# A change to a kernel

A Trainium2 kernel in Tile for eight cores. Each change is traced through the code before it is run; then its result is given, and at the end why.

## The inputs

From the reference program:

~~~python
kernel_name = 'mk_conv_preact_d2_conv_nchw768_9aa759'
~~~

The reference program's inputs, by name, type and shape, before any split over the cores:

~~~text
x: bfloat16 [2, 768, 64, 64]
L0_conv_in_proj_w: bfloat16 [1536, 768]
L0_conv_conv_w: bfloat16 [1536, 1, 3, 3]
L0_conv_conv_b: bfloat16 [1536]
L0_conv_x_proj_w: bfloat16 [56, 1536]
L0_conv_dt_w: bfloat16 [1, 1536, 48]
L0_conv_dt_b: bfloat16 [1, 1536]
L0_conv_A_log: bfloat16 [1, 1536, 4]
L0_conv_D_param: bfloat16 [1, 1536]
L0_conv_ln_g: bfloat16 [1536]
L0_conv_ln_b: bfloat16 [1536]
L0_conv_out_proj_w: bfloat16 [768, 1536]
L1_conv_w1: bfloat16 [2, 32, 24, 96]
L1_conv_b1: bfloat16 [2, 32, 96]
L1_conv_w2: bfloat16 [2, 32, 96, 24]
L1_conv_b2: bfloat16 [2, 32, 24]
~~~

## The kernel

This version passes the check below. Parts that the changes do not touch are left out, as marked.

~~~python
import contextlib
import math
import ml_dtypes
import numpy as np
import concourse.bass as bass
from concourse import mybir
from concourse.kernels.custom_comms import mesh
from concourse.libnrt import PhysicalAddress
from concourse.replica_groups import get_dma_mask_from_physical, logical_to_physical_core_id
F32 = mybir.dt.float32
BF = mybir.dt.bfloat16
ACT = mybir.ActivationFunctionType
OP = mybir.AluOpType
GROUPS = [list(range(8))]
PSUM = bass.MemoryType.PSUM
DRAM = bass.MemoryType.DRAM
NCH = 4
CT = 1024
LAM = 0.01
def input_shard_spec():
    q = ("core_b", "hbm")
    a = ("core_a", "core_b", "hbm")
    return {
        "L0_conv_in_proj_w": (q, None),
        "L0_conv_conv_w": (q, None, None, None),
        "L0_conv_conv_b": (q,),
        "L0_conv_x_proj_w": (None, q),
        "L0_conv_dt_w": (None, q, None),
# ... lines 29 to 34 stand in the diff
        "L1_conv_b2": (None, a, None),
    }
def _routes(arm):
    r = arm.logical % 8
    phys = [logical_to_physical_core_id(arm.logical - r + k, arm.node_id_4) for k in range(8)]
    masks = [get_dma_mask_from_physical(p, phys[0]) for p in phys]
    return r, PhysicalAddress.from_phys(phys[0], node_id=arm.node_id_4), masks
def _send_to_rank0(tc, cc, recv, dst, src, final):
    for arm in tc.SwitchCoreId([mybir.EngineType.Pool, mybir.EngineType.SP]):
        r, to, masks = _routes(arm)
        if r:
# ... lines 46 to 92 left out
def kernel(tc, ins, outs):
# ... lines 94 to 103 left out
    g3b_d = nc.inline_tensor(np.stack([g3[:, cm], g3[:, 48 + cm]], 1).copy(), name="gn2_sum_b")
    idf_d = nc.inline_tensor(np.eye(128, dtype=np.float32), name="ident_f")
    xv = ins["x"].rearrange("b (k p) h w -> p (b k) (h w)", p=128)
    es = contextlib.ExitStack()
    with es:
        per = es.enter_context(tc.tile_pool(name="per", bufs=1))
# ... lines 110 to 113 left out
        idb = T("id")
# ... lines 115 to 121 left out
        oc = per.tile([128, 128], BF, name="oc")
# ... lines 123 to 125 left out
        nc.vector.memset(oc[:], 1.0 / 128.0)
        def l1_weights():
            w1v, w2v, b1v = ins["L1_conv_w1"], ins["L1_conv_w2"], ins["L1_conv_b1"]
            nc.sync.dma_start(out=g3t[:], in_=g3b_d[:, :, :])
            nc.sync.dma_start(out=idf2[:], in_=idf_d[0:96, 0:96])
            b2v = ins["L1_conv_b2"].rearrange("(o a) g c -> o (a g c)", o=1)
            nc.sync.dma_start(out=b2t[:], in_=b2v.to_broadcast([128, 192]))
            for r in range(2):
                for hf in range(2):
                    for g2 in range(2):
                        g = hf * 2 + g2
                        for o in range(2):
                            nc.sync.dma_start(out=W1[r * 64 + g2 * 24:r * 64 + g2 * 24 + 24, hf, o * 192 + g2 * 96:o * 192 + g2 * 96 + 96], in_=w1v[r, g])
                        f0 = r * 192 + g2 * 96
                        for mt in range(3):
                            lo, hi = max(f0, mt * 128), min(f0 + 96, mt * 128 + 128)
                            if lo < hi:
                                nc.sync.dma_start(out=B1b[lo - mt * 128:hi - mt * 128, hf * 3 + mt:hf * 3 + mt + 1], in_=b1v[r, g, lo - f0:hi - f0].unsqueeze(1))
                                for o in range(2):
                                    nc.sync.dma_start(out=W2[lo - mt * 128:hi - mt * 128, hf, mt, o * 48 + g2 * 24:o * 48 + g2 * 24 + 24], in_=w2v[r, g, lo - f0:hi - f0, :])
        def l1_weights2():
            nc.vector.tensor_scalar(W1[64:128, :, 0:192], W1[64:128, :, 0:192], -1.0, None, OP.mult)
            nc.vector.tensor_scalar(W2[64:128, :, 1, 0:48], W2[64:128, :, 1, 0:48], -1.0, None, OP.mult)
            nc.vector.tensor_scalar(W2[:, :, 2, 0:48], W2[:, :, 2, 0:48], -1.0, None, OP.mult)
# ... lines 150 to 152 left out
        def rsqrt(a):
            nc.gpsimd.tensor_scalar(a, a, 1e-5, None, OP.add)
            nc.gpsimd.tensor_tensor(a, a, mh[0:a.shape[0], 0:a.shape[1]], OP.pow)
        def layer0():
            l0 = contextlib.ExitStack()
            with l0:
                wp = l0.enter_context(tc.tile_pool(name="wp", bufs=1))
                psm = l0.enter_context(tc.tile_pool(name="psm", bufs=3, space=PSUM))
                ps1 = l0.enter_context(tc.tile_pool(name="ps1", bufs=1, space=PSUM))
                drp = l0.enter_context(tc.tile_pool(name="drp", bufs=2, space=DRAM))
                a2 = l0.enter_context(tc.tile_pool(name="a2", bufs=2))
                a1 = l0.enter_context(tc.tile_pool(name="a1", bufs=1))
                def mmtile():
                    return psm.tile([128, 512], F32, name="mm")
# ... lines 167 to 174 stand in the diff
                mr = wp.tile([128, 6, 2], F32, name="mr")
                idf = wp.tile([128, 128], F32, name="idf")
                dg = wp.tile([128, 54, 64], BF, name="dg")
                dgD = wp.tile([128, 3, 128], BF, name="dgD")
                car = wp.tile([128, 3, 4], BF, name="car")
                pv = wp.tile([128, 3, 7], BF, name="pv")
                pf = wp.tile([128, 3, 7], F32, name="pf")
                An = wp.tile([128, 3, 4], F32, name="An")
                convw = wp.tile([128, 6, 9], BF, name="convw")
                on = wp.tile([128, 128], BF, name="on")
                nc.gpsimd.memset(car[:], 0.0)
                nc.gpsimd.memset(on[:], 1.0)
                E_ = mybir.EngineType
                ORD = {E_.PE, E_.Activation, E_.DVE, E_.Pool}
                xtiles = {}
                def load_x(c):
                    xb = []
                    for i in range(2):
                        xb.append(a2.tile([128, 6, 512], BF, name="xb"))
                        rb = 2 * c + i
                        nc.sync.dma_start(out=xb[i][:], in_=xv[:, bass.ds(bsel * 6, 6), rb * 512:(rb + 1) * 512])
                    xh = None
                    if c < NCH - 1:
                        xh = a2.tile([128, 6, 64], BF, name="xh")
                        nc.sync.dma_start(out=xh[:], in_=xv[:, bass.ds(bsel * 6, 6), (c + 1) * CT:(c + 1) * CT + 64])
                    return xb, xh
                def in_begin(c):
                    xs = a2.tile([128, 6, 10, 66], BF, name="xs")
                    xtiles[c] = xs
                    nc.gpsimd.memset(xs[:, :, :, 0:1], 0.0)
                    nc.gpsimd.memset(xs[:, :, :, 65:66], 0.0)
                    if c == 0:
                        nc.gpsimd.memset(xs[0:64, :, 0, :], 0.0)
                    if c == NCH - 1:
                        nc.gpsimd.memset(xs[64:128, :, 9, :], 0.0)
                def in_tile(c, t, xb):
                    xs = xtiles[c]
                    p = mmtile()
                    for kt in range(6):
                        for i in range(2):
                            nc.tensor.matmul(p[64 * i:64 * i + 64, :], Wi[:, kt, t * 64:(t + 1) * 64], xb[i][:, kt, :], start=(kt == 0), stop=(kt == 5), tile_position=(0, 64 * i))
                    nc.scalar.activation(xs[:, t, 1:9, 1:65], p[:].rearrange("p (a b) -> p a b", a=8), ACT.Identity, bias=nb[:, t:t + 1])
                def in_halo(c, xh):
                    xs = xtiles[c]
                    p = smtile()
# ... lines 220 to 226 stand in the diff
                    nc.sync.dma_start(out=xs[0:64, a:b, 9, 1:65], in_=xs[64:128, a:b, 1, 1:65])
                    if c > 0:
# ... lines 229 to 259 stand in the diff
                    for t in range(3):
                        for hf in range(2):
                            nc.tensor.matmul(p[64 * hf:64 * hf + 64, :], xpT[:, t, :], u[:, t, hf * 512:(hf + 1) * 512], start=(t == 0), stop=(t == 2), tile_position=(0, 64 * hf))
                    return p
                def gather(p):
                    xp = a1.tile([128, 512], BF, name="xp")
                    nc.vector.tensor_copy(xp[:], p[:])
                    ag = a1.tile([128, 8, 512], BF, name="ag")
                    mesh.tile_mesh_allgather_device(tc, ag[:], xp[:], "R p c -> S p R c", replica_groups=GROUPS)
                    return ag
# ... lines 270 to 277 stand in the diff
                    for bb, lo, hi in ((0, 0, 2048), (1, 1024, 4096), (0, 2048, 4096), (1, 0, 1024)):
                        nc.sync.dma_start(out=xst[:, bb, lo:hi], in_=xcv[bass.ds(pid * 96, 96), bb, lo:hi])
                    gst = st0.tile([96, 96], F32, name="gst")
                    nc.sync.dma_start(out=gst[:], in_=g3_d[:, :])
                    wi = st0.tile([128, 3, 768], BF, name="wi")
                    nc.sync.dma_start(out=wi[:], in_=ins["L0_conv_in_proj_w"].rearrange("(t p) k -> p t k", p=128))
                    nc.sync.dma_start(out=tab[:], in_=tab_d[:, :])
                    for i in range(2):
                        nc.sync.dma_start(out=convw[i * 64:i * 64 + 64], in_=ins["L0_conv_conv_w"].rearrange("(t p) o a b -> p t (o a b)", p=64))
                    x0 = load_x(0)
                    xpw = st0.tile([56, 384], BF, name="xpw")
                    nc.sync.dma_start(out=xpw[:], in_=ins["L0_conv_x_proj_w"][:, :])
                    dtw = st0.tile([128, 3, 48], BF, name="dtw")
                    nc.sync.dma_start(out=dtw[:], in_=ins["L0_conv_dt_w"].rearrange("o (t p) r -> p (o t) r", p=128))
                    nc.sync.dma_start(out=pv[:, :, 0], in_=ins["L0_conv_conv_b"].rearrange("(t p) -> p t", p=128))
                    nc.sync.dma_start(out=pv[:, :, 1], in_=ins["L0_conv_dt_b"].rearrange("o (t p) -> p (o t)", p=128))
                    nc.sync.dma_start(out=pv[:, :, 2], in_=ins["L0_conv_D_param"].rearrange("o (t p) -> p (o t)", p=128))
                    nc.sync.dma_start(out=pv[:, :, 3:7], in_=ins["L0_conv_A_log"].rearrange("o (t p) n -> p (o t) n", p=128))
                    nc.sync.dma_start(out=idf[:], in_=idf_d[:, :])
                    sc = st0.tile([96, 2, 2], F32, name="sc")
                    junk = st0.tile([96, 3072], BF, name="junk")
                    acc = st0.tile([96, 2], F32, name="acc")
                    nc.scalar.activation(junk[:], xst[:, 1, 1024:4096], ACT.Identity, accum_out=acc[:, 0:1])
                    nc.scalar.activation(junk[:], xst[:, 1, 1024:4096], ACT.Square, accum_out=acc[:, 1:2])
                    st = st0.tile([96, 10, 6], F32, name="bst")
# ... lines 303 to 306 left out
                    m2 = st0.tile([96, 2], F32, name="m2")
                    nc.vector.tensor_tensor(m2[:], sc[:, :, 0], sc[:, :, 0], OP.mult)
                    nc.vector.tensor_tensor(sc[:, :, 1], sc[:, :, 1], m2[:], OP.add)
                    nc.vector.tensor_scalar(acc[:], acc[:], 1.0 / 4096.0, None, OP.mult)
                    nc.vector.scalar_tensor_tensor(sc[:, 1, :], sc[:, 1, :], 0.25, acc[:], OP.mult, OP.add)
                    gp = smtile()
                    nc.tensor.matmul(gp[0:96, 0:4], gst[:], sc[:].rearrange("p a b -> p (a b)"), start=True, stop=True)
                    gs = st0.tile([96, 2, 2], F32, name="gs")
                    nc.vector.tensor_scalar(gs[:].rearrange("p a b -> p (a b)"), gp[0:96, 0:4], 4096.0, None, OP.mult)
                    gm = st0.tile([96, 2], F32, name="gm")
                    nc.vector.tensor_tensor(gm[:], gs[:, :, 0], gs[:, :, 0], OP.mult)
                    nc.vector.tensor_tensor(gs[:, :, 1], gs[:, :, 1], gm[:], OP.subtract)
                    rsqrt(gs[:, :, 1])
                    gall = drp.tile([8, 96, 4], F32, name="gall")
# ... lines 321 to 334 stand in the diff
                    wr = st0.tile([128, 6, 384], BF, name="wr")
                    for kt in range(6):
                        p = psm.tile([128, 384], BF, name="mm")
                        for t in range(3):
                            nc.tensor.transpose(p[:, t * 128:(t + 1) * 128], wi[:, t, kt * 128:(kt + 1) * 128], idb)
                        nc.vector.tensor_copy(wr[:, kt, :], p[:])
                    id64 = T("id64")
                    nc.vector.tensor_tensor(dg[:], id64.unsqueeze(1).to_broadcast([128, 54, 64]), convw[:].rearrange("p a b -> p (a b)").unsqueeze(2).to_broadcast([128, 54, 64]), OP.mult)
                    p = psm.tile([128, 3, 56], BF, name="mm")
                    for t in range(3):
                        nc.tensor.transpose(p[:, t, :], xpw[:, t * 128:(t + 1) * 128], idb[0:56, 0:56])
                    nc.gpsimd.memset(xpT[:], 0.0)
                    nc.vector.tensor_copy(xpT[:, :, 0:56], p[:])
                    p = psm.tile([48, 3, 128], BF, name="mm")
                    for t in range(3):
                        nc.tensor.transpose(p[:, t, :], dtw[:, t, :], idb)
                    nc.gpsimd.memset(dtT[:], 0.0)
                    for i in range(2):
                        nc.vector.tensor_copy(dtT[i * 64:i * 64 + 48], p[:])
                    for t in range(3):
# ... lines 355 to 376 stand in the diff
                        nc.vector.tensor_copy(mhl[:, :, 0], mr[:, :, 0])
                        nc.vector.tensor_tensor(mhl[:, :, 1], mr[:, :, 0], mhl[:, :, 0], OP.subtract)
                        nbp = ps1.tile([128, 512], F32, name="yp0")
                        for t in range(6):
                            for kt in range(6):
                                for i in range(2):
                                    nc.tensor.matmul(nbp[64 * i:64 * i + 64, 2 * t:2 * t + 2], Wi[:, kt, t * 64:(t + 1) * 64], mhl[:, kt, :], start=(kt == 0), stop=(kt == 5), tile_position=(0, 64 * i))
# ... lines 384 to 390 stand in the diff
                        for t in range(4, 6):
# ... lines 392 to 411 stand in the diff
                d5 = l0.enter_context(tc.tile_pool(name="d5", bufs=4, reuse_waits="tile"))
                def summ(ag):
                    p = smtile()
                    for j in range(4):
                        nc.tensor.matmul(p[:], idb, ag[:, bass.ds(bsel * 4 + j, 1), :], start=(j == 0), stop=(j == 3))
                    xd = d1.tile([128, 512], BF, name="xd")
                    nc.vector.tensor_copy(xd[:], p[:])
                    bcd = drp.tile([8, CT], BF, name="bcd")
                    for hf in range(2):
                        nc.sync.dma_start(out=bcd[:, hf * 512:(hf + 1) * 512], in_=xd[64 * hf + 48:64 * hf + 56, :])
                    bc = d2.tile([128, 8, CT], BF, name="bc")
# ... lines 423 to 435 stand in the diff
                def step(K):
                    c, t, n = K // 12, (K % 12) // 4, K % 4
                    if n == 0:
                        dus[0] = d1.tile([128, CT], BF, name="du")
                        nc.vector.tensor_tensor(dus[0][:], DE[c][:, t, :], U[c][:, t, :], OP.mult)
                    db = d1.tile([128, CT], BF, name="db")
                    nc.vector.tensor_tensor(db[:], dus[0][:], BC[c][:, n, :], OP.mult)
                    h = d2.tile([128, CT], BF, name="h")
                    nc.vector.tensor_tensor_scan(h[:], dAs.pop(K)[:], db[:], 0.0 if c == 0 else car[:, t, n:n + 1], OP.mult, OP.add)
                    if c < LAST:
                        nc.gpsimd.tensor_copy(car[:, t, n:n + 1], h[:, CT - 1:CT])
                    hc = d5.tile([128, CT], BF, name="hc")
                    hcs[K] = hc
                    (nc.vector if K >= 12 * NCH - 2 else nc.gpsimd).tensor_tensor(hc[:], h[:], BC[c][:, 4 + n, :], OP.mult)
                def expo(K):
                    c, t, n = K // 12, (K % 12) // 4, K % 4
                    dAs[K] = d3.tile([128, CT], F32, name="dA")
                    nc.scalar.activation(dAs[K][:], DE[c][:, t, :], ACT.Exp, scale=An[:, t, n:n + 1])
                def ysum(K):
                    c, t, n = K // 12, (K % 12) // 4, K % 4
                    if t == 0 and n == 0:
                        YS[c] = d1.tile([128, 8, 3, 128] if c < LAST else [128, 3, 8, 128], BF, name="ys")
                    if n == 0:
                        yps[0] = [ps1.tile([128, 512], F32, name="yp%d" % hf) for hf in range(2)]
                        for hf in range(2):
                            nc.tensor.matmul(yps[0][hf][:], dgD[:, t, :], U[c][:, t, hf * 512:(hf + 1) * 512], start=True, stop=False)
                    hc = hcs.pop(K)
                    for hf in range(2):
                        nc.tensor.matmul(yps[0][hf][:], idb, hc[:, hf * 512:(hf + 1) * 512], start=False, stop=(n == 3))
                    if n == 3:
                        for hf in range(2):
                            dst = YS[c][:, hf * 4:hf * 4 + 4, t, :] if c < LAST else YS[c][:, t, hf * 4:hf * 4 + 4, :]
                            nc.scalar.copy(dst, yps[0][hf][:].rearrange("p (a b) -> p a b", a=4))
                def exch(c):
                    YR[c] = dl.tile([128, 8, 384], BF, name="yr")
                    mesh.tile_mesh_alltoall_device(tc, YR[c][:], YS[c][:].rearrange("p s t f -> p s (t f)"), replica_groups=GROUPS)
                def exch_t(c, t):
                    if t == 0:
                        yl = a1.tile([128, 8, 512], BF, name="ag")
                        YR[c] = yl[:].rearrange("p a b -> p (a b)")[:, 0:3072].rearrange("p (t s f) -> p t s f", t=3, s=8)
                    mesh.tile_mesh_alltoall_device(tc, YR[c][:, t], YS[c][:, t], replica_groups=GROUPS)
                XR = {}
                def xrload(c):
                    XR[c] = dl.tile([128, 2, 6, 128], BF, name="xr")
                    for bb in range(2):
                        nc.sync.dma_start(out=XR[c][:, bb], in_=xv[:, bb * 6:bb * 6 + 6, bass.ds(pid * 128 + c * CT, 128)])
                def resid(c):
                    XT[c] = dl.tile([128, 2, 768], BF, name="xtb")
# ... lines 484 to 490 stand in the diff
                OA = {}
                def opm(c, bb, kts):
                    if (c, bb) not in OA:
                        if c == LAST and bb == 1:
                            OA[c, bb] = [mmtile()[:], mmtile()[:]]
                        else:
                            o2 = ps1.tile([128, 2, 512], F32, name="oA")
                            OA[c, bb] = [o2[:, 0, :], o2[:, 1, :]]
                    A0, A1 = OA[c, bb]
                    for kt in kts:
# ... lines 501 to 531 stand in the diff
                        nc.gpsimd.tensor_tensor(x1[:], XA[0][:], XT[c][:, bb, :], OP.add)
                    else:
# ... lines 534 to 540 stand in the diff
                    for K in range(3):
                        expo(K)
                    for t in range(4, 6):
# ... lines 544 to 551 stand in the diff
                    return g
                def mids(c):
# ... lines 554 to 594 stand in the diff
                at(B + 12, lambda: xrload(LAST))
                at(B + 13, lambda: resid(LAST))
                with tc.manual_schedule(engines=ORD):
                    N = 12 * NCH
                    nxt = 3
                    for K in range(N + 3):
                        if 2 <= K < N + 2:
# ... lines 602 to 608 stand in the diff
                            nxt += 1
                    for bb in range(2):
                        opm(LAST, bb, [0, 3, 6, 9, 1, 4, 7, 10, 2, 5, 8, 11])
                        ostat(LAST, bb)
                        oscale(LAST, bb)
                        osend(LAST, bb)
        layer0()
        with tc.tile_pool(name="l1a", bufs=1) as la, tc.tile_pool(name="l1b", bufs=2) as lb, \
                tc.tile_pool(name="l1h", bufs=2) as lh, tc.tile_pool(name="l1d", bufs=1, space=DRAM) as ld, contextlib.ExitStack() as lx, \
                tc.tile_pool(name="l1p", bufs=2, space=PSUM) as lp, tc.tile_pool(name="l1q", bufs=4, space=PSUM) as lq:
            def pt():
# ... lines 620 to 625 left out
            cc = lx.enter_context(tc.collective(replica_groups=GROUPS, shared_outs=[a[:] for a in als], sems=8))
            turn = [0]
            def evac(o, i):
                turn[0] ^= 1
                if turn[0]:
                    nc.scalar.copy(o, i)
# ... lines 632 to 635 left out
            def l1(bb):
                Y = lb.tile([96, 64, 64], BF, name="Y")
                gr = pq()
                for g in range(4):
                    p = pt()
                    for i in range(8):
                        l = X[:, bb, g * 8 + i, :]
# ... lines 643 to 647 left out
                nc.vector.tensor_reduce(st[:, 0:1], Y[:, 0, :], mybir.AxisListType.X, OP.add)
                nc.vector.tensor_scalar(st[:, 0:1], st[:, 0:1], 8.0, None, OP.mult)
                gj2 = lb.tile([96, 96], F32, name="gj2")
                nc.vector.scalar_tensor_tensor(gj2[:], gr[0:96, 0:96], 1.0, idf2[:], OP.mult, OP.mult, accum_out=st[:, 1:2])
                p = pq()
                for hf in range(2):
                    nc.tensor.matmul(p[:, hf * 2:hf * 2 + 2], g3t[:, hf, :], st[:], start=True, stop=True)
                ms = lb.tile([128, 2, 4], F32, name="ms")
                nc.vector.tensor_copy(ms[:, :, 0:2], p[:, 0:4].rearrange("p (a b) -> p a b", a=2))
                nc.vector.tensor_tensor(ms[:, :, 2], ms[:, :, 0], ms[:, :, 0], OP.mult)
                nc.vector.tensor_tensor(ms[:, :, 1], ms[:, :, 1], ms[:, :, 2], OP.subtract)
                for hf in range(2):
                    rsqrt(ms[:, hf, 1:2])
                nc.vector.scalar_tensor_tensor(ms[:, :, 3], ms[:, :, 0], -64.0, ms[:, :, 1], OP.mult, OP.mult)
                Z = lb.tile([128, 33 * 96], BF, name="Z")
                nc.gpsimd.memset(Z[:, 32 * 96:], 0.0)
                for g in range(2):
                    p = ptb()
                    for i in range(16):
                        j = g * 16 + i
                        nc.tensor.transpose(p[:, i // 8, (i % 8) * 96:(i % 8) * 96 + 96], Y[:, 2 * j:2 * j + 2, :].rearrange("c r h -> c (r h)"), idb[0:96, 0:96])
                    evac(Z[:, g * 1536:(g + 1) * 1536].rearrange("p (a b) -> p a b", a=2), p[:, :, 0:768])
                    yield
                S = lb.tile([128, 2, 33, 64], BF, name="S")
                for g in range(5):
                    us = [u for u in range(g * 8, min(g * 8 + 8, 33))]
                    n = len(us) * 64
                    for hf in range(2):
                        p = pq()
                        for u in us:
                            for r in range(2):
# ... lines 679 to 682 left out
                                j = max(u - 1, 0) * 96 + hf * 48
# ... lines 684 to 696 left out
                def mlp1(k):
                    u0, u1 = chunks[k][0]
# ... lines 699 to 710 left out
                def mlp2(k):
                    u0 = chunks[k][0][0]
                    t0, t1 = chunks[k][1]
                    H = Hs.pop(k)
                    U = lh.tile([128, 4, 192], BF, name="U")
# ... lines 716 to 719 left out
                    for i, tt in enumerate(range(t0, t1)):
# ... lines 721 to 726 left out
                        for j in range(6):
                            hf, mt = j // 3, j % 3
# ... lines 729 to 743 left out
                def s3(k):
                    t0, t1 = chunks[k][1]
                    U = Us.pop(k)
# ... lines 747 to 779 left out
                for e in range(4):
# ... lines 781 to 790 left out
                    _send_to_rank0(tc, cc, cc.sems[bb * 4 + e], al[:], O[:], ov[1:8])
# ... lines 792 to 803 left out
~~~

## The check

Each version is built for the chip and then run in the instruction-level simulator with its race detector on. The run must end, and the outputs must be finite and agree with the reference within bounds. A version can fail by a data race, a semaphore race, a deadlock, NaN or inf, wrong values, a read of memory that it has not written, or a refusal by the build. The simulator fills memory that was never written with NaN and refuses most reads of bytes that still belong to an earlier tile. Tile gives a tile its slot at its first write; tiles of one tag take their slots in the order in which the code first writes them, while other ready work may be reordered; a deadlock over slots is found when the kernel is built.

## Change 1, to the kernel above

~~~diff
--- before.py
+++ after.py
@@ -29,6 +29,7 @@
         "L0_conv_dt_b": (None, q),
         "L0_conv_A_log": (None, q, None),
         "L0_conv_D_param": (None, q),
+        "L0_conv_out_proj_w": (a, None),
         "L1_conv_w1": (None, a, None, None),
         "L1_conv_b1": (None, a, None),
         "L1_conv_w2": (None, a, None, None),
@@ -167,8 +168,8 @@
                 def smtile():
                     return ps1.tile([128, 512], F32, name="sm")
                 Wi = wp.tile([128, 6, 384], BF, name="Wi")
-                Wo = wp.tile([128, 12, 772], BF, name="Wo")
-                wdg = wp.tile([128, 6, 128], BF, name="wdg")
+                Wo = wp.tile([128, 8, 13, 98], BF, name="Wo")
+                wmy = wp.tile([128, 13, 98], BF, name="wmy")
                 xpT = wp.tile([128, 3, 64], BF, name="xpT")
                 dtT = wp.tile([128, 3, 128], BF, name="dtT")
                 nb = wp.tile([128, 6], F32, name="nb")
@@ -220,7 +221,7 @@
                     for t in range(6):
                         for kt in range(6):
                             nc.tensor.matmul(p[64:128, t * 64:t * 64 + 64], Wi[:, kt, t * 64:(t + 1) * 64], xh[:, kt, :], start=(kt == 0), stop=(kt == 5), tile_position=(0, 64))
-                    nc.vector.tensor_tensor(xs[64:128, :, 9, 1:65], p[64:128, 0:384].rearrange("p (a b) -> p a b", a=6), nb[64:128, :].unsqueeze(2).to_broadcast([64, 6, 64]), OP.add)
+                    return lambda: nc.vector.tensor_tensor(xs[64:128, :, 9, 1:65], p[64:128, 0:384].rearrange("p (a b) -> p a b", a=6), nb[64:128, :].unsqueeze(2).to_broadcast([64, 6, 64]), OP.add)
                 def rows(c, a, b):
                     xs = xtiles[c]
                     nc.sync.dma_start(out=xs[64:128, a:b, 0, 1:65], in_=xs[0:64, a:b, 8, 1:65])
@@ -229,31 +230,31 @@
                         nc.sync.dma_start(out=xs[0:64, a:b, 0, 1:65], in_=xtiles[c - 1][64:128, a:b, 8, 1:65])
                 def in_end(c, xh):
                     if xh is not None:
-                        in_halo(c, xh)
+                        in_halo(c, xh)()
                     rows(c, 0, 6)
+                def conv_t(c, t, ps):
+                    xs = xtiles[c]
+                    for k in range(9):
+                        dy, dx = k // 3, k % 3
+                        for i in range(2):
+                            for c2 in range(2):
+                                nc.tensor.matmul(ps[i][64 * c2:64 * c2 + 64, :].rearrange("p (a b) -> p a b", a=8), dg[64 * i:64 * i + 64, (t * 2 + c2) * 9 + k, :], xs[64 * i:64 * i + 64, t * 2 + c2, dy:dy + 8, dx:dx + 64], start=(k == 0), stop=(k == 8), tile_position=(64 * i, 64 * c2))
                 def conv(c):
-                    xs = xtiles[c]
                     res = []
-                    for t in range(3):
-                        if t == 2:
-                            o2 = ps1.tile([128, 2, 512], F32, name="oA")
-                            ps = [o2[:, 0, :], o2[:, 1, :]]
-                        elif t == 1:
-                            ps = [mmtile()[:], smtile()[:]]
-                        else:
-                            ps = [mmtile()[:], mmtile()[:]]
+                    for t in range(2):
+                        ps = [mmtile(), mmtile() if t == 0 else smtile()]
                         res.append(ps)
-                        for k in range(9):
-                            dy, dx = k // 3, k % 3
-                            for i in range(2):
-                                for c2 in range(2):
-                                    nc.tensor.matmul(ps[i][64 * c2:64 * c2 + 64, :].rearrange("p (a b) -> p a b", a=8), dg[64 * i:64 * i + 64, (t * 2 + c2) * 9 + k, :], xs[64 * i:64 * i + 64, t * 2 + c2, dy:dy + 8, dx:dx + 64], start=(k == 0), stop=(k == 8), tile_position=(64 * i, 64 * c2))
+                        conv_t(c, t, ps)
                     return res
-                def silu(res):
+                def silu(c, res):
                     u = a2.tile([128, 3, CT], BF, name="u")
-                    for t in range(3):
+                    for t in (0, 1, 2):
                         for i in range(2):
-                            nc.scalar.activation(u[:, t, i * 512:(i + 1) * 512], res[t][i], ACT.Silu, bias=pf[:, t, 0:1])
+                            nc.scalar.activation(u[:, t, i * 512:(i + 1) * 512], res[t][i][:], ACT.Silu, bias=pf[:, t, 0:1])
+                        if t == 0:
+                            ps = [mmtile(), mmtile()]
+                            res.append(ps)
+                            conv_t(c, 2, ps)
                     return u
                 def xproj(u):
                     p = smtile()
@@ -270,8 +271,6 @@
                 U, DE, BC, AG, XD, YS, YR, XT, CV, XP, XL = ({} for _ in range(11))
                 tmp = contextlib.ExitStack()
                 with tmp:
-                    stb = tmp.enter_context(tc.tile_pool(name="stb", bufs=1))
-                    wo = stb.tile([128, 6, 1536], BF, name="wo")
                     st0 = tmp.enter_context(tc.tile_pool(name="st0", bufs=1))
                     xst = st0.tile([96, 2, 4096], BF, name="xst")
                     xcv = ins["x"].rearrange("b c h w -> c b (h w)")
@@ -321,14 +320,13 @@
                     mesh.tile_mesh_allgather_device(tc, gall[:], gs[:].rearrange("p a b -> p (a b)"), "R p c -> S R p c", replica_groups=GROUPS)
                     gv = gall[:].rearrange("r p c -> (r p) c").rearrange("(t p) (b s) -> p t b s", p=128, b=2)
                     nc.sync.dma_start(out=mr[:].rearrange("p t (o s) -> p t o s", o=1), in_=gv[:, :, bass.ds(bsel, 1), :])
-                    gB = st0.tile([128, 1536], BF, name="gB")
-                    bB = st0.tile([128, 1536], BF, name="bB")
-                    for h in range(2):
-                        nc.gpsimd.tensor_copy(wo[:, 3 * h:3 * h + 1, 0:1], mr[:, 0:1, 0:1])
-                        nc.sync.dma_start(out=wo[:, 3 * h:3 * h + 3], in_=ins["L0_conv_out_proj_w"].rearrange("(t p) d -> p t d", p=128)[:, 3 * h:3 * h + 3])
-                        if h == 0:
-                            nc.sync.dma_start(out=bB[:], in_=ins["L0_conv_ln_b"].rearrange("(o k) -> o k", o=1).partition_broadcast(128))
-                            nc.sync.dma_start(out=gB[:], in_=ins["L0_conv_ln_g"].rearrange("(o k) -> o k", o=1).partition_broadcast(128))
+                    won = st0.tile([96, 1536], BF, name="won")
+                    gB = st0.tile([96, 1536], BF, name="gB")
+                    bB = st0.tile([96, 1536], BF, name="bB")
+                    nc.gpsimd.tensor_copy(won[:, 0:1], mr[0:96, 0, 0:1])
+                    nc.sync.dma_start(out=won[:], in_=ins["L0_conv_out_proj_w"][:, :])
+                    nc.sync.dma_start(out=bB[:], in_=ins["L0_conv_ln_b"].rearrange("(o k) -> o k", o=1).partition_broadcast(96))
+                    nc.sync.dma_start(out=gB[:], in_=ins["L0_conv_ln_g"].rearrange("(o k) -> o k", o=1).partition_broadcast(96))
                     nc.vector.tensor_copy(pf[:], pv[:])
                     nc.scalar.activation(An[:], pf[:, :, 3:7], ACT.Exp)
                     nc.vector.tensor_scalar(An[:], An[:], -1.0, None, OP.mult)
@@ -355,22 +353,27 @@
                         nc.vector.tensor_scalar(dgD[:, t, :], idb, pf[:, t, 2:3], None, OP.mult)
                     mhl = st0.tile([128, 6, 2], BF, name="mhl")
                     nbs = st0.tile([128, 6, 2], F32, name="nbs")
-                    wsum = wp.tile([128, 6, 2], F32, name="wsum")
+                    wsum = st0.tile([96, 2], F32, name="wsum")
+                    wdg = st0.tile([96, 96], BF, name="wdg")
+                    junkw = st0.tile([96, 1536], BF, name="junkw")
                     in_begin(0)
                     in_begin(1)
-                    def wred(t):
-                        nc.vector.scalar_tensor_tensor(junkw[:], wo[:, t, :], 1.0, bB[:], OP.mult, OP.mult, accum_out=wsum[:, t, 0:1])
-                        nc.vector.scalar_tensor_tensor(wo[:, t, :], wo[:, t, :], 1.0, gB[:], OP.mult, OP.mult, accum_out=wsum[:, t, 1:2])
-                        nc.vector.tensor_scalar(wsum[:, t, 1:2], wsum[:, t, 1:2], 1.0 / 1536.0, None, OP.mult)
-                        nc.vector.tensor_scalar(wo[:, t, :], wo[:, t, :], wsum[:, t, 1:2], None, OP.subtract)
-                        nc.vector.tensor_scalar(wdg[:, t, :], idb, wsum[:, t, 0:1], None, OP.mult)
-                    junkw = st0.tile([128, 1536], BF, name="junkw")
-                    def wprep(kts):
-                        for kt in kts:
-                            p = psm.tile([128, 768], BF, name="mm")
-                            for t in range(6):
-                                nc.tensor.transpose(p[:, t * 128:(t + 1) * 128], wo[:, t, kt * 128:(kt + 1) * 128], idb)
-                            nc.scalar.copy(Wo[:, kt, 0:768], p[:])
+                    nc.gpsimd.memset(wmy[:, 0:12, 96:97], 1.0)
+                    def wred():
+                        nc.vector.scalar_tensor_tensor(junkw[:], won[:], 1.0, bB[:], OP.mult, OP.mult, accum_out=wsum[:, 0:1])
+                        nc.vector.scalar_tensor_tensor(won[:], won[:], 1.0, gB[:], OP.mult, OP.mult, accum_out=wsum[:, 1:2])
+                        nc.vector.tensor_scalar(wsum[:, 1:2], wsum[:, 1:2], 1.0 / 1536.0, None, OP.mult)
+                        nc.vector.tensor_scalar(won[:], won[:], wsum[:, 1:2], None, OP.subtract)
+                        nc.vector.tensor_scalar(wdg[:], idb[0:96, 0:96], wsum[:, 0:1], None, OP.mult)
+                    def wprep():
+                        for h in range(2):
+                            p = psm.tile([128, 6, 96], BF, name="mm")
+                            for k in range(6):
+                                nc.tensor.transpose(p[:, k, :], won[:, (h * 6 + k) * 128:(h * 6 + k + 1) * 128], idb[0:96, 0:96])
+                            nc.scalar.copy(wmy[:, h * 6:h * 6 + 6, 0:96], p[:])
+                        p = mmtile()
+                        nc.tensor.matmul(p[:, 0:96], on[0:96, :], wdg[:], start=True, stop=True)
+                        nc.scalar.copy(wmy[:, 12, 0:96], p[:, 0:96])
                     with tc.manual_schedule(engines=ORD):
                         for kt in range(6):
                             nc.vector.tensor_scalar(Wi[:, kt, :], wr[:, kt, :], mr[:, kt, 1:2], None, OP.mult)
@@ -384,7 +387,7 @@
                         nc.vector.tensor_copy(nbs[:].rearrange("p a b -> p (a b)"), nbp[:, 0:12])
                         nc.vector.scalar_tensor_tensor(nb[:], nbs[:, :, 0], -1.0, nbs[:, :, 1], OP.mult, OP.subtract)
                         in_tile(0, 0, x0[0])
-                        in_halo(0, x0[1])
+                        in_halo(0, x0[1])()
                         for t in range(1, 4):
                             in_tile(0, t, x0[0])
                         rows(0, 0, 4)
@@ -392,20 +395,18 @@
                             in_tile(0, t, x0[0])
                         rows(0, 4, 6)
                         XL[1] = load_x(1)
-                        for t in range(4):
-                            wred(t)
                         cv0 = conv(0)
-                        u0 = silu(cv0)
+                        u0 = silu(0, cv0)
                         in_tile(1, 0, XL[1][0])
                         px = xproj(u0)
                         ag0 = gather(px)
-                        for t in range(4, 6):
-                            wred(t)
-                        for t in range(1, 4):
+                        wred()
+                        for t in range(1, 3):
                             in_tile(1, t, XL[1][0])
+                        wprep()
+                        in_tile(1, 3, XL[1][0])
                 dl = l0.enter_context(tc.tile_pool(name="dl", bufs=1, reuse_waits="tile"))
                 dl2 = l0.enter_context(tc.tile_pool(name="dl2", bufs=2, reuse_waits="tile"))
-                pad = dl.tile([128, 800], BF, name="pad")
                 d2 = l0.enter_context(tc.tile_pool(name="d2", bufs=2, reuse_waits="tile"))
                 d1 = l0.enter_context(tc.tile_pool(name="d1", bufs=1, reuse_waits="tile"))
                 d3 = l0.enter_context(tc.tile_pool(name="d3", bufs=4, reuse_waits="tile"))
@@ -423,13 +424,15 @@
                     for lo, hi in ((0, 1), (1, 4), (4, 8)):
                         nc.sync.dma_start(out=bc[:, lo:hi, :], in_=bcd[lo:hi, :].partition_broadcast(128))
                     return xd, bc
-                def delta(xd):
+                def delta_h(xd, de, js):
+                    for j in js:
+                        t, hf = j // 2, j % 2
+                        p = mmtile()
+                        nc.tensor.matmul(p[:], dtT[64 * hf:64 * hf + 64, t, :], xd[64 * hf:64 * hf + 64, :], start=True, stop=True, tile_position=(64 * hf, 0))
+                        nc.scalar.activation(de[:, t, hf * 512:(hf + 1) * 512], p[:], ACT.Softplus, bias=pf[:, t, 1:2])
+                def delta(xd, js=range(6)):
                     de = d2.tile([128, 3, CT], BF, name="de")
-                    for t in range(3):
-                        for hf in range(2):
-                            p = mmtile()
-                            nc.tensor.matmul(p[:], dtT[64 * hf:64 * hf + 64, t, :], xd[64 * hf:64 * hf + 64, :], start=True, stop=True, tile_position=(64 * hf, 0))
-                            nc.scalar.activation(de[:, t, hf * 512:(hf + 1) * 512], p[:], ACT.Softplus, bias=pf[:, t, 1:2])
+                    delta_h(xd, de, js)
                     return de
                 dAs, hcs, yps, dus = {}, {}, {}, {}
                 LAST = NCH - 1
@@ -484,7 +487,7 @@
                     for bb in range(2):
                         for s in range(2):
                             p = mmtile()
-                            nc.tensor.matmul(p[:, 0:384], on[:], wdg[:, s * 3:s * 3 + 3, :], start=True, stop=False, skip_group_check=True)
+                            nc.tensor.matmul(p[:, 0:384], oc[:], Wo[:, s * 4:s * 4 + 4, 12, 0:96], start=True, stop=False, skip_group_check=True)
                             for k in range(3):
                                 nc.tensor.matmul(p[:, k * 128:(k + 1) * 128], XR[c][:, bb, s * 3 + k, :], idb, start=False, stop=(k == 2), skip_group_check=True)
                             nc.scalar.copy(XT[c][:, bb, s * 384:(s + 1) * 384], p[:, 0:384])
@@ -501,31 +504,35 @@
                         j, t = kt // 3, kt % 3
                         l = YR[c][:, bb * 4 + j, t * 128:t * 128 + 128] if c < LAST else YR[c][:, t, bb * 4 + j, :]
                         s0, sp = kt == kts[0] and kt == 0, kt == 11
-                        nc.tensor.matmul(A0[:, 0:384], l, Wo[:, kt, 0:384], start=s0, stop=sp, skip_group_check=True)
+                        nc.tensor.matmul(A0[:, 0:384], l, Wo[:, 0:4, kt, 0:96], start=s0, stop=sp, skip_group_check=True)
                         nc.tensor.matmul(A0[:, 384:512], l, l, start=False, stop=sp, skip_group_check=True)
-                        nc.tensor.matmul(A1[:, 0:385], l, Wo[:, kt, 384:769], start=s0, stop=sp, skip_group_check=True)
+                        nc.tensor.matmul(A1[:, 0:388], l, Wo[:, 4:8, kt, 0:97], start=s0, stop=sp, skip_group_check=True)
                 SS = {}
                 def ostat(c, bb):
                     A0, A1 = OA[c, bb]
                     gj = dl.tile([128, 128], BF, name="gj")
                     ss = SS[c, bb] = dl2.tile([128, 4], F32, name="ss")
                     nc.vector.scalar_tensor_tensor(gj[:], A0[:, 384:512], 1.0 / 1536.0, idf[:], OP.mult, OP.mult, accum_out=ss[:, 0:1])
-                    nc.vector.tensor_scalar(ss[:, 1:2], A1[:, 384:385], 1.0 / 1536.0, None, OP.mult)
+                    nc.vector.tensor_scalar(ss[:, 1:2], A1[:, 96:97], 1.0 / 1536.0, None, OP.mult)
                     nc.vector.tensor_tensor(ss[:, 2:3], ss[:, 1:2], ss[:, 1:2], OP.mult)
                     nc.vector.tensor_tensor(ss[:, 3:4], ss[:, 0:1], ss[:, 2:3], OP.subtract)
                     rsqrt(ss[:, 3:4])
                 XA = {}
+                def av(s, A0, A1):
+                    if s == 0:
+                        return A0[:, 0:384].rearrange("p (a b) -> p a b", a=4)
+                    return A1[:, 0:388].rearrange("p (a b) -> p a b", a=4)[:, :, 0:96]
                 def oscale(c, bb):
                     A0, A1 = OA[c, bb]
                     ss = SS[c, bb]
                     if c < LAST:
                         XA[0] = dl.tile([128, 768], BF, name="xa")
                         for s in range(2):
-                            nc.scalar.activation(XA[0][:, s * 384:s * 384 + 384], (A0, A1)[s][:, 0:384], ACT.Identity, scale=ss[:, 3:4])
+                            nc.scalar.activation(XA[0][:, s * 384:s * 384 + 384].rearrange("p (a b) -> p a b", a=4), av(s, A0, A1), ACT.Identity, scale=ss[:, 3:4])
                     else:
                         XA[0] = dl2.tile([128, 768], BF, name="x1")
                         for s in range(2):
-                            nc.vector.scalar_tensor_tensor(XA[0][:, s * 384:s * 384 + 384], (A0, A1)[s][:, 0:384], ss[:, 3:4], XT[c][:, bb, s * 384:s * 384 + 384], OP.mult, OP.add)
+                            nc.vector.scalar_tensor_tensor(XA[0][:, s * 384:s * 384 + 384].rearrange("p (a b) -> p a b", a=4), av(s, A0, A1), ss[:, 3:4], XT[c][:, bb, s * 384:s * 384 + 384].rearrange("p (a b) -> p a b", a=4), OP.mult, OP.add)
                 def osend(c, bb):
                     if c < LAST:
                         x1 = dl2.tile([128, 768], BF, name="x1")
@@ -534,7 +541,6 @@
                         x1 = XA[0]
                     mesh.tile_mesh_alltoall_device(tc, X[:, bb, c * 8:(c + 1) * 8, :], x1[:].rearrange("p (s f) -> p s f", s=8), replica_groups=GROUPS)
                 U[0] = u0
-                nc.gpsimd.memset(Wo[:, :, 768:769], 1.0)
                 with tc.manual_schedule(engines=ORD):
                     XD[0], BC[0] = summ(ag0)
                     DE[0] = delta(XD[0])
@@ -544,8 +550,8 @@
                         in_tile(1, t, XL[1][0])
                     in_end(1, XL[1][1])
                 plan = {}
-                def at(K, fn):
-                    plan.setdefault(K, []).append(fn)
+                def at(K, fn, late=0):
+                    plan.setdefault(K, []).append((late, fn))
                 def sett(d, k, f):
                     def g():
                         d[k] = f()
@@ -554,41 +560,49 @@
                     XD[c], BC[c] = summ(AG[c])
                 at(2, l1_weights)
                 at(30, l1_weights2)
-                at(1, sett(XL, 2, lambda: load_x(2)))
+                at(2, sett(XL, 2, lambda: load_x(2)))
                 at(5, lambda: in_begin(2))
                 at(11, sett(XL, 3, lambda: load_x(3)))
                 at(14, lambda: in_begin(3))
-                for j in range(4):
-                    at(5 + j, lambda j=j: wprep((3 * j, 3 * j + 1, 3 * j + 2)))
-                OFF = (1, 1, 3)
+                at(3, lambda: mesh.tile_mesh_allgather_device(tc, Wo[:].rearrange("p r a b -> p r (a b)"), wmy[:].rearrange("p a b -> p (a b)"), "R p c -> S p R c", replica_groups=GROUPS))
+                HL, DQ = {}, {}
+                def dfin(c):
+                    delta_h(XD[c], DQ[c], range(3, 6))
+                    DE[c] = DQ[c]
+                XL_HALO = {2: 9, 3: None}
+                OFF = (1, 0, 0)
                 for c in range(LAST):
                     B = 12 * c + OFF[c]
                     at(B, sett(CV, c + 1, lambda c=c: conv(c + 1)))
-                    at(B + 3, sett(U, c + 1, lambda c=c: silu(CV[c + 1])))
+                    at(B + 3, sett(U, c + 1, lambda c=c: silu(c + 1, CV[c + 1])))
                     at(B + 4, sett(XP, c + 1, lambda c=c: xproj(U[c + 1])))
-                    at(B + 5, sett(AG, c + 1, lambda c=c: gather(XP[c + 1])))
-                    at(B + 7, lambda c=c: mids(c + 1))
-                    at(B + 8, sett(DE, c + 1, lambda c=c: delta(XD[c + 1])))
-                for c, steps in ((2, (5, 6, 7, 8, 10, 11)), (3, (18, 20, 22, 23, 24, 25))):
+                    at(B + (5 if c == 0 else 6), sett(AG, c + 1, lambda c=c: gather(XP[c + 1])))
+                    at(B + (7 if c == 0 else 8), lambda c=c: mids(c + 1))
+                    at(B + 9, sett(DQ, c + 1, lambda c=c: delta(XD[c + 1], range(3))))
+                    at(B + 9, lambda c=c: dfin(c + 1), 1)
+                for c, steps in ((2, (6, 6, 7, 8, 9, 9)), (3, (16, 17, 18, 19, 20, 22))):
                     for t, K in enumerate(steps):
-                        at(K, lambda c=c, t=t: in_tile(c, t, XL[c][0]))
-                    at(steps[5], lambda c=c: in_end(c, XL[c][1]))
+                        at(K, lambda c=c, t=t: in_tile(c, t, XL[c][0]), 2)
+                    if XL_HALO[c] is not None:
+                        at(XL_HALO[c], sett(HL, c, lambda c=c: in_halo(c, XL[c][1])), 3)
+                        at(XL_HALO[c] + 2, lambda c=c: HL[c](), 3)
+                    at(steps[3], lambda c=c: rows(c, 0, 4), 3)
+                    at(steps[5], lambda c=c: rows(c, 4, 6), 3)
                 for c in range(LAST):
-                    at(12 * c + 14, lambda c=c: exch(c))
+                    at(12 * c + 15, lambda c=c: exch(c))
                     B = 12 * c + 12
                     at(B + 2, lambda c=c: xrload(c))
                     at(B + 5, lambda c=c: opm(c, 0, range(0, 6)))
                     at(B + 6, lambda c=c: opm(c, 0, range(6, 12)))
-                    at(B + 8, lambda c=c: ostat(c, 0))
+                    at(B + 7, lambda c=c: ostat(c, 0))
                     at(B + 8, lambda c=c: resid(c))
-                    at(B + 9, lambda c=c: oscale(c, 0))
-                    at(B + 10, lambda c=c: osend(c, 0))
-                    z = 0 if c + 1 < LAST else 1
-                    at(B + 10 - z, lambda c=c: opm(c, 1, range(0, 6)))
-                    at(B + 11 - z, lambda c=c: opm(c, 1, range(6, 12)))
-                    at(B + 12 - z, lambda c=c: ostat(c, 1))
-                    at(B + 13 - z, lambda c=c: oscale(c, 1))
-                    at(B + 14 - z, lambda c=c: osend(c, 1))
+                    at(B + 8, lambda c=c: oscale(c, 0))
+                    at(B + 9, lambda c=c: osend(c, 0))
+                    at(B + 9, lambda c=c: opm(c, 1, range(0, 6)))
+                    at(B + 10, lambda c=c: opm(c, 1, range(6, 12)))
+                    at(B + 12, lambda c=c: ostat(c, 1))
+                    at(B + 13, lambda c=c: oscale(c, 1))
+                    at(B + 14, lambda c=c: osend(c, 1))
                 B = 12 * LAST
                 for t in range(3):
                     at(B + 4 * t + 6, lambda t=t: exch_t(LAST, t))
@@ -602,7 +616,7 @@
                             ysum(K - 2)
                         if K < N:
                             step(K)
-                        for fn in plan.get(K, ()):
+                        for _, fn in sorted(plan.get(K, ()), key=lambda e: e[0]):
                             fn()
                         while nxt < N and nxt <= K + 3 and nxt // 12 in DE:
                             expo(nxt)
~~~

### Trace

1. The diff, in order.
   - The spec shards `L0_conv_out_proj_w` eight ways on dim 0.
   - `Wo` becomes `[128, 8, 13, 98]`, and `wmy` `[128, 13, 98]` is new in `wp`.
   - `in_halo` returns its evacuation as a lambda.
   - `conv` keeps t = 0, 1 (tags mm, mm, mm, sm). `silu` now runs t = 2 on two more mm tiles, so oA is no longer used there.
   - `stb`/`wo` go; `won`, `wdg`, `wsum` and `junkw` live in `st0` at 96 partitions.
   - `wred` and `wprep` build one rank's slice.
   - `pad` goes, and `delta` is split.
   - `resid`, `opm`, `ostat` and `oscale` use the new `Wo` layout.
   - The plan gets `late` keys and moved steps, plus an allgather of `wmy` into `Wo` at K=3.

2. Layout. Rank R holds rows 96R to 96R+95, so `won` is `[96, 1536]`. Its transposes put `won[a, kt*128+p]` at `wmy[p, kt, a]`, and the gather puts that at `Wo[p, R, kt, a]`. Column 96R+a is the old column d. `Wo[:, 0:4, kt, 0:96]` gives 384 columns and `Wo[:, 4:8, kt, 0:97]` gives 388, both under 512. The sum column for R=4 lands at 96, which `A1[:, 96:97]` reads. `av` drops the 97th column of each group. Values agree.

3. Bias. `on[0:96, :]` against diagonal `wdg` gives the 96 biases on each of 128 partitions, stored at `wmy[:, 12, 0:96]`. In `resid`, `oc` holds 1/128 and the sum over 128 equal rows returns the bias exactly. The Trainium skill's matmul rule (`lhsT.T @ rhs`) supports both products. This closes.

4. PSUM. mm has 3 banks, sm 1, yp0 and yp1 1 each, oA 2: eight in all. `conv` holds three mm and sm from B to B+3, so any mm user between would wait on a later ACT instruction. Windows are K = 1–4, 12–15, 24–27. `in_tile` runs at 6–9 and 16–22, `delta` at 10, 21, 33, `resid` at 20, 32, 44, 49. None falls inside. In `silu`, t=0 is read by ACT first, then two mm tiles are free for `conv_t(c, 2, ps)`, whose PE work precedes the later ACT reads. No cycle.

5. sm. `xproj` at 5, 16, 28 is copied by `gather` at 6, 18, 30. `mids` is at 8, 20, 32. The halo of chunk 2 takes sm at 9 and its DVE add is at 11; `conv(2)` asks for sm at 12. No sm request falls between a write and its evacuation, so this holds.

6. Is xs complete before `conv`? For chunk 2, tiles 0–3 are done at 6, 6, 7, 8 and `rows(2, 0, 4)` runs at 8 with key 3 after key 2. Tiles 4, 5 are at 9, then `rows(2, 4, 6)`, and the halo add is at 11 before `conv(2)` at 12. Chunk 3 gets rows at 19 and 22 before 24, and its row 9 is zeroed by `in_begin(3)`. `in_begin(3)` at 14 reuses the slot of xs(1), last read at 4 and by the row DMAs of 8 and 9.

7. Expo supply. DE[1] is set at K=10, DE[2] at 21, DE[3] at 33. `step(12)`, `step(24)` and `step(36)` find their dA ready, because the while loop runs after the plan. U[2] at 15 reuses U[0], last read by `ysum(8)` at K=10. U[3] at 27 reuses U[1], last read at 22.

8. Tail order. `osend(2, 1)` moves to K=50, while `resid(LAST)` writes the one `xtb` slot at 49. Is this a deadlock? ACT order at 49 is `oscale(2, 1)` and then the `resid` copies, which wait for the Pool add at 50. That add needs only XA from `oscale(2, 1)`, XT[2] and an x1 slot freed by earlier sends. PE stalls on mm behind ACT, but nothing Pool needs is behind it. `range(N + 3)` reaches 50, so no entry is lost. It only delays.

9. Other single slots. `ys` of chunk c is sent at 12c+15 and first rewritten at 12c+17, after the alltoall's read. oA of bb=0 is read at B+8, and bb=1 starts at B+9. `yr` is rewritten at 12c+27 after the last `opm` at 12c+22.

10. Space. In the main phase, `Wo` grows 18528 → 20384 (+1856) and `wmy` replaces the old `wdg` (2548 against 1536). The small `wsum` leaves, and `pad` gives back 1600: about +1.2 KiB. Setup loses the 18432-byte `wo`. Part of `per` is left out, so the total cannot be formed; growth is small.

11. Who writes `wmy`? There are four kinds of writer. `nc.gpsimd.memset(wmy[:, 0:12, 96:97], 1.0)` covers column 96 of rows 0–11. Two copies cover `wmy[:, h * 6:h * 6 + 6, 0:96]`, rows 0–11, columns 0–95. `nc.scalar.copy(wmy[:, 12, 0:96], p[:, 0:96])` covers row 12, columns 0–95. Nothing covers `wmy[:, 0:12, 97]` or `wmy[:, 12, 96:98]`: 14 elements per partition, 28 bytes of 2548.

12. Who reads them? The K=3 allgather takes `wmy[:].rearrange("p a b -> p (a b)")`, all 1274 elements. So it reads 14 elements per partition that no line wrote. `wp` is opened after `per`, with no printed earlier tile at its address, so the bytes are the NaN fill rather than another tile's data.

13. Does the NaN reach arithmetic? `opm` stops at column 96 of rows 0–11, and `resid` reads row 12 columns 0–95. `Wo[..., 97]` and `Wo[:, :, 12, 96:98]` have no compute reader. Outputs would stay finite; the exposure is the gather's own read of unwritten bytes, which the check names as a failure. Other gather inputs whose writers are printed are whole: `xp` is copied in full and x1 is written in both halves. The body of `tile_mesh_allgather_device` is not printed.

14. Weighing. Schedule, slots, layout and numbers close. The riskiest new access is the allgather over all of `wmy`, certain on every schedule: 14 elements per partition are read unwritten. It remains harmless only if a copy of never-consumed fill is tolerated. The forecast leans to a read of memory never written, with a pass the close alternative.

Verdict before the run: it reads memory that it has not written, or goes out of bounds (chance of passing: 45 in 100).

### Result

The version read memory that it had not written, or went out of bounds.

~~~text
concourse.bass_interp.WorkerFailure: Worker process crashed during simulation: 2 (exit code 1), 4 (exit code 1), 5 (exit code 1), 7 (exit code 1)
Worker 2 raised RuntimeError: Attempt to read data for sbuf tensor wmy_138 (id: 19) accessed memory that's partially uninitialized
(The other workers' errors are in this exception's `raised`, and on stderr.)
~~~

## Trying a fix

Steps 11 and 12 found this fault. The message's partially uninitialized `wmy_138` is the `wmy` tile whose 14 unwritten elements per partition (column 97 of rows 0–11, columns 96 and 97 of row 12) the K=3 allgather reads. A repair must write them before that gather, without touching the ones.

~~~diff
--- before.py
+++ after.py
@@ -359,4 +359,5 @@
                     in_begin(0)
                     in_begin(1)
+                    nc.gpsimd.memset(wmy[:, :, 96:98], 0.0)
                     nc.gpsimd.memset(wmy[:, 0:12, 96:97], 1.0)
                     def wred():
~~~

The zero memset covers columns 96 and 97 of all 13 rows, the second memset restores the ones in rows 0–11, and the copies fill columns 0–95, so all 1274 elements are written. Both memsets run on Pool before the copies, and Tile orders their overlap. No space or slot changes. The risk is a second fault behind the first, in the moved schedule, the tight space or the gather into `Wo`, since the first run stopped early. Chance of passing: 77 in 100.

The patched version passed the check.

The run confirms that the read of unwritten bytes is gone and that no second fault lay behind it; the patched version was not run on a chip. The patch only quiets the check, since no result uses the added zeros, and it gives up nothing of the change.

"A repair must write them" is too strong: keeping them out of the gather would also do. "without touching the ones" does not fit the patch, which zeroes their places first. No overlap of data puts the memsets "before the copies", and no such order is needed, since their columns are disjoint.

## Why change 1 failed

The deciding rule is the check's: a transfer such as this allgather that reads bytes no line wrote fails, even where no compute instruction uses them. Before the change `Wo` also had unwritten columns, 769 to 771, but it was filled locally and read only in columns 0 to 768. By the code a chip's results would not change, since `opm` and `resid` skip the leftover bytes (not run).

On a chip. Only the checker objects to this; by the code and the pages no harm to the result on a chip follows (not run).

The trace in hindsight. Steps 11 and 12 decided it: the list of writers set against the whole-tile read.

Step 11 is false in its count: "There are four kinds of writer". It lists three kinds: one memset, the transposed copies and the bias copy, which run as four instructions. Its 14 elements and 28 bytes recount correctly.

The result settles the doubt in steps 13 and 14 over whether a copy of never-consumed bytes is tolerated: the simulator refuses the read. The patched version differs from the failing one only in one added memset, so the schedule and slot findings of steps 4 to 9 agree with its pass. Step 10 could not total the space, and step 13 left the unprinted body of `tile_mesh_allgather_device` open.

To carry over. When a change starts sending a whole padded tile through a gather or another transfer, add up the elements its writers cover against the tile's shape: padding that no matmul consumes still counts as read by the transfer.
